# A change to a kernel

A Trainium2 kernel in raw Bass. Each change is traced through the code before it is run; then its result is given, and at the end why.

## The inputs

The reference program's inputs, by name, type and shape:

~~~text
x: float32 [4, 1024, 256]
ctx_1024: float32 [4, 154, 256]
mask_BxSxS2_if1: int32 [4, 1024, 154]
L0_attn_Wd_q_w: float32 [256, 128]
L0_attn_Wd_q_b: float32 [128]
L0_attn_Wu_q_w: float32 [128, 256]
L0_attn_Wu_q_b: float32 [256]
L0_attn_Wq_r_w: float32 [128, 256]
L0_attn_Wq_r_b: float32 [256]
L0_attn_Wk_r_w: float32 [256, 256]
L0_attn_Wk_r_b: float32 [256]
L0_attn_Wd_kv_w: float32 [256, 128]
L0_attn_Wd_kv_b: float32 [128]
L0_attn_Wu_k_w: float32 [128, 256]
L0_attn_Wu_k_b: float32 [256]
L0_attn_Wu_v_w: float32 [128, 256]
L0_attn_Wu_v_b: float32 [256]
L0_attn_Wo_w: float32 [256, 256]
L0_attn_Wo_b: float32 [256]
L0_xattn_W0: float32 [256, 256]
L0_xattn_b0: float32 [256]
L0_xattn_W1: float32 [256, 256]
L0_xattn_b1: float32 [256]
L0_xattn_W2: float32 [256, 256]
L0_xattn_b2: float32 [256]
L0_xattn_W3: float32 [256, 256]
L0_xattn_b3: float32 [256]
L0_ffn_choice_w: float32 [8, 256]
L0_ffn_w1: float32 [8, 256, 512]
L0_ffn_w2: float32 [8, 512, 256]
~~~

## The kernel

This version passes the check below. Parts that the changes do not touch are left out, as marked.

~~~python
from contextlib import ExitStack
import numpy as np
import concourse.bass as bass
from concourse import mybir
F32 = mybir.dt.float32
BF16 = mybir.dt.bfloat16
I32 = mybir.dt.int32
U32 = mybir.dt.uint32
ALU = mybir.AluOpType
ACT = mybir.ActivationFunctionType
AX = mybir.AxisListType
P = 128
B, S, D = 4, 1024, 256
H = 16
HD = D // H
SK = 154
SKR = SK - P
T = S // P
C = D // P
N = 512
HALVES = S // N
LAT = 128
E, F = 8, 512
CAP = S * 2 // E
EPS = 1e-5
TERMS = [(0, 0), (0, 1), (0, 2), (1, 0), (1, 1), (2, 0)]
KQ = HD * len(TERMS)
KM = KQ + 3
MASKED = -float(2 ** 120)
SCALE_SELF = float(1.0 / np.sqrt(np.float32(H + LAT + LAT)))
SCALE_CROSS = float(1.0 / np.sqrt(np.float32(HD)))
G = 2
TILES = G * HALVES
NG = H // G
V32 = 32
# ... lines 36 to 39 left out
FRONT = TURN_IN + TURN_CTX + LATENTS + [("q", "D")] * 8 + [("k", "D")] * 8 + VALUES
# ... lines 41 to 56 left out
FIRST, EACH, LAST = Plan(FRONT), Plan(MID + TURN_IN + TURN_CTX + LATENTS, WOVEN), Plan(MID, BACK)
class Place:
    def __init__(self, plan, b=0):
        self.plan, self.b, self.nth, self.waited = plan, b, plan.nth, {}
    def made(self, upto):
        before = 0 if self.plan is FIRST else self.b * len(EACH.items) + len(FRONT)
        return before + (upto + START)
    def taken(self, engine, upto):
        ahead = 10 ** 6
        before = (0 if self.plan is FIRST
                  else self.b * EACH.taken(engine, ahead) + FIRST.taken(engine, ahead))
        return before + (self.plan.taken(engine, upto) + START)
    def bank(self, idx):
        return (idx - self.plan.start[idx]) % 8
    def piece(self, i):
        name, n = (("q", 4 * (i // 2) + 2 + i % 2) if i < 4 else ("k", 4 * (i // 2 - 2) + 2 + i % 2) if i < 8
                   else ("kx", 0) if i == 8 else ("qx", i - 9))
        return self.nth(name, n)
# ... lines 75 to 93 stand in the diff
        if last <= st - LAG:
# ... lines 95 to 114 stand in the diff
COPIED = 16
BITS = 30
AT_ONCE = 2
TRIES = 2 ** AT_ONCE - 1
TURNS = BITS // AT_ONCE
COLS = 5
UNITS = 2 * B
ORDER_SELF = schedule(SM_SELF // NG, ST_SELF // NG, 12, TURN_SELF)
# ... lines 123 to 130 stand in the diff
SM_ALL, ST_ALL = SM_SELF + SM_CROSS, ST_SELF + ST_CROSS
def decoder_block(nc, a, out):
    ctx = ExitStack()
    with ctx:
        def sb(name, shape, dt=F32):
            return ctx.enter_context(nc.sbuf_tensor(name, shape, dt))
        def sem(name):
            return ctx.enter_context(nc.semaphore(name))
        def dram(name, shape, dt):
            return nc.dram_tensor(name, shape, dt, kind="Internal").ap()
        PS = ctx.enter_context(nc.psum_tensor("banks", [P, 8, N], F32))
        q_parts = dram("q_parts", (3, D, S), BF16)
        k_parts = dram("k_parts", (3, D, S), BF16)
        kx_parts = dram("kx_parts", (P, 3, C, SK), BF16)
# ... lines 145 to 147 left out
        identb = sb("identb", [P, P], BF16)
# ... lines 149 to 165 left out
        wch = sb("wch", [P, C, E])
# ... lines 167 to 169 left out
        oT = sb("oT", [P, NG, N])
        early = oT[:, :, :].rearrange("p g n -> p (g n)")
        mask_i = early[:, 0:T * SK].bitcast(I32).rearrange("p (t k) -> p t k", k=SK)
        xT = sb("xT", [P, C, S])
        cxT = sb("cxT", [P, C, SK])
        maskb = sb("maskb", [P, T, 160], BF16)
        pT = sb("pT", [P, RING_P, N])
        full, rest = pT[:, 4:6, :], pT[:, 6:8, :]
        ctkv = sb("ctkv", [P, S])
        z = sb("z", [P, T, D])
        iota_f = z[:, 0, :]
        part = sb("part", [P, RING, 3, N], BF16)
        qst = sb("qst", [P, H, S], BF16)
        kst = sb("kst", [P, H, S], BF16)
        kxst = sb("kxst", [P, H, 160], BF16)
# ... lines 185 to 192 stand in the diff
        rz = sb("rz", [P, 2, H])
        xb = sb("xb", [P, T, D])
        st6 = sb("st6", [P, T, 6])
        mv = sb("mv", [P, T, 2])
        ve = sb("ve", [P, T])
        rstd = sb("rstd", [P, T])
        lg = sb("lg", [P, T, E])
        lgm = sb("lgm", [P, T])
        lge = sb("lge", [P, T, E])
        lgs = sb("lgs", [P, T])
        prob = sb("prob", [P, T, B * E])
        room_k = kst[:, :, :].rearrange("p h n -> p (h n)").bitcast(F32)
        x = room_k[:, 0:T * D].rearrange("p (t d) -> p t d", d=D)
        xTf = room_k[:, T * D:2 * T * D].rearrange("p (c n) -> p c n", c=C)
        by_cos = room_k[:, 2 * T * D:2 * T * D + C * N].rearrange("p (c n) -> p c n", c=C)
        by_sin = room_k[:, 2 * T * D + C * N:2 * T * D + 2 * C * N].rearrange("p (c n) -> p c n", c=C)
        cx = room_k[:, 3 * T * D:3 * T * D + 2 * D].rearrange("p (t d) -> p t d", d=D)
        ctq = room_k[:, 3 * T * D + 2 * D:3 * T * D + 2 * D + S]
        q_room = qst[:, :, :].rearrange("p h n -> p (h n)").bitcast(F32)
        k_room = kst[:, :, :].rearrange("p h n -> p (h n)").bitcast(F32)
# ... lines 213 to 227 left out
        BE = B * E
# ... lines 229 to 240 left out
        step = tries(vroom((TRIES + 1) * BE))
# ... lines 242 to 290 left out
        s_mask = sem("mask_ready")
# ... lines 292 to 295 left out
        s_p4 = sem("parts_ready")
        s_pw = [sem(f"parts_stored{i}") for i in range(RING)]
        s_ql = [sem(f"q_stack_loaded{i}") for i in range(2)]
        s_kl = [sem(f"k_stack_loaded{i}") for i in range(2)]
        s_kx = sem("kx_stack_loaded")
# ... lines 301 to 306 stand in the diff
        s_st = sem("scores_ready")
        s_ex = sem("exp_ready")
        s_pu = sem("exp_used")
        s_ave = sem("values_taken")
        s_z = sem("stats_ready")
# ... lines 312 to 321 left out
        def wait_apart(eng, *waits):
            values = [v if isinstance(v, int) else eng.to_reg(v) for v in waits[1::2]]
            eng.wait_ge(s_id, 1)
            for semaphore, value in zip(waits[0::2], values):
                eng.wait_ge(semaphore, value)
        from_one = [s_xb, s_item, s_mask, s_p2, s_evd, s_eva, s_x2, s_nt, s_ne, s_gt, s_y, s_si, s_te, s_ye,
                    s_pk, s_pe2] + s_pw + s_nl
        @blk.sync
        def _(sp):
            for semaphore in from_one:
                sp.sem_inc(semaphore, START)
            def load_x(b):
                if not isinstance(b, int):
                    wait_apart(sp, s_pu, (b - 1) * ST_ALL + ST_SELF)
                sp.dma_start(x[:, :, :], ROWS_P(a["x"][bass.ds(b * S, S), :])).then_inc(s_x, 16)
                sp.dma_start(cx[:, 0, :], a["ctx"][bass.ds(b * SK, P), :]).then_inc(s_x, 16)
                sp.dma_start(cx[0:SKR, 1, :], a["ctx"][bass.ds(b * SK + P, SKR), :]).then_inc(s_x, 16)
# ... lines 339 to 367 left out
            def rows_of(parts, c, half):
                rows = parts.rearrange("k (h c d) n -> k c h d n", c=C, d=HD // C)
# ... lines 370 to 374 left out
            def load_minus_max(b, n, g):
                sp.wait_ge(s_ne, b * 2 * NG + n + 1 + START)
                for p in range(3):
                    sp.dma_start(qst[KQ + p:KQ + p + 1, g * G:(g + 1) * G, :],
                                 nmT[p * G:(p + 1) * G, n % 2, :]).then_inc(s_nl[n % 2], 16)
# ... lines 380 to 385 left out
            def store_keys(b):
# ... lines 387 to 390 left out
                sp.dma_start(kst[KQ:KM, :, :].rearrange("p h (a n) -> p (h a) n", n=P),
                             onesb[0:KM - KQ, :].rearrange("p (a n) -> p a n", a=1).to_broadcast(
                                 [KM - KQ, H * T, P])).then_inc(s_on, 16)
# ... lines 394 to 396 left out
                for c in range(C):
                    for t, term in enumerate(TERMS):
                        src = kx_parts[:, term[1], c, :].rearrange("(h d) n -> d h n", d=HD)
                        sp.dma_start(kxst[t * HD:(t + 1) * HD, c * 8:(c + 1) * 8, 0:SK], src).then_inc(s_kx, 16)
# ... lines 401 to 438 left out
            sp.wait_ge(s_pu, B * ST_ALL)
# ... lines 440 to 446 left out
            with sp.Fori(0, E // 2 - 1) as i:
                for half in range(2):
                    wait_apart(sp, s_y, i * UNITS + B * (half + 1) + START)
                    load_expert(i * 2 + 2 + half, half)
            def load_sum(b):
                sp.wait_ge(s_sc[b], E * 32 + COPIED)
# ... lines 453 to 464 left out
            sp.wait_ge(s_x2, B * 16 + START)
        @blk.gpsimd
        def _(pool):
            steps = [0]
            def link(ins):
                steps[0] += 1
                ins.then_inc(s_pool, 1)
                pool.wait_ge(s_pool, steps[0])
# ... lines 473 to 486 left out
            for tile in (V[:, :, :, :], Vx[:, :, :], Vr[:, :, :]):
                link(pool.memset(tile, 0.0))
            link(pool.memset(V[:, :, :, HD:HD + 1], 1.0))
            link(pool.memset(Vx[:, :, HD:HD + 1], 1.0))
            link(pool.memset(Vr[:, :, HD:HD + 1], 1.0))
            link(pool.memset(kxst[:, :, :], 1.0))
            link(pool.memset(kxst[0:KQ, :, SK:160], 0.0))
            pool.memset(maskb[:, :, SK:160], MASKED).then_inc(s_ms, 1)
            def split(b, i0, i1):
                for i in range(i0, i1 + 1):
                    if i < i1:
                        p, r, cols = i % 2, i % RING, C * SK if i == 8 else N
# ... lines 499 to 501 left out
                        pool.tensor_tensor(rest[:, p, 0:cols], full[:, p, 0:cols], part[:, r, 0, 0:cols],
                                           ALU.subtract).then_inc(s_p2, 1)
                    if i > i0:
                        i -= 1
                        p, r, cols = i % 2, i % RING, C * SK if i == 8 else N
# ... lines 507 to 512 stand in the diff
                    pool.wait_ge(s_z, b * 4 + n * 2 + half + 1)
                    pool.tensor_tensor(rstd[:, tiles], ve[:, tiles], mhalf[:, tiles], ALU.pow).then_inc(s_rs, 1)
            def residual(b):
                wait_apart(pool, s_xl, b * 16 + 16)
                pool.tensor_tensor(xb[:, :, :], xb[:, :, :], brow[:, 1:2, :].to_broadcast([P, T, D]),
                                   ALU.add).then_inc(s_xb, 1)
            def mask_bias(b):
                wait_apart(pool, s_mi, b * 16 + 16)
                pool.tensor_scalar(maskb[:, :, 0:SK], mask_i[:, :, :], 0.0, MASKED, ALU.is_equal,
                                   ALU.mult).then_inc(s_mask, 1)
            def batch(b, more):
                rsqrt(b, 0)
                pool.wait_ge(s_ln, b * 2 * T + T)
# ... lines 526 to 531 stand in the diff
                if more:
# ... lines 533 to 542 stand in the diff
            pool.wait_ge(s_x2, B * 16 + START)
            for b in range(B):
                rows = slice(b * S, (b + 1) * S)
                pool.dma_start(acc_rows[rows, :], x2_rows[rows, :]).then_inc(s_sc[b], COPIED)
            for b in range(B):
                pool.wait_ge(s_sc[b], COPIED)
# ... lines 549 to 560 left out
            def experts(i, last):
                for u in range(UNITS):
                    half, b = divmod(u, B)
# ... lines 564 to 566 left out
                    if more:
                        wait_apart(pool, s_gt, i * UNITS + u + 1 + START)
                        gather(b, 1 - half)
                    wait_apart(pool, s_ye, i * UNITS + u + 1 + START, s_sc[b], (i * 2 + half) * 32 + COPIED)
# ... lines 571 to 574 left out
            with pool.Fori(0, E // 2 - 1) as i:
                experts(i, False)
            experts(E // 2 - 1, True)
# ... lines 578 to 580 left out
        def _(act):
            def taken_before(at, idx):
                act.wait_ge(s_item, at.made(idx + 1))
            def copy_item(at, idx, dst, cols=N):
                taken_before(at, idx)
                act.activation(dst, PS[:, at.bank(idx), 0:cols], ACT.Copy).then_inc(s_eva, 1)
            def part1(at, b, i, cols):
                p, r = i % 2, i % RING
                act.wait_ge(s_evd, at.taken("D", at.piece(i) + 1))
                act.wait_ge(s_pw[r], 48 * (b * PIECES_OF[r] + (i // RING)) + START)
                act.activation(part[:, r, 0, 0:cols], full[:, p, 0:cols], ACT.Copy).then_inc(s_p1, 1)
            def part2(b, i, cols):
# ... lines 593 to 618 stand in the diff
                        part1(at, b, i, C * SK if i == 8 else N)
                    if i > i0:
                        part2(b, i - 1, C * SK if i == 9 else N)
            def turned_half(at, name):
                for n in (1, 3):
                    copy_item(at, at.nth(name, n), xT[:, n // 2, (n % 2) * N:(n % 2 + 1) * N])
            def logits_exp(b):
                act.wait_ge(s_ls, b + 1)
                act.activation(lge[:, :, :], lg[:, :, :], ACT.Exp).then_inc(s_le, 1)
            def rest_of_batch(b, more):
                at = Place(EACH if more else LAST, b)
                turned_half(at, "oT")
# ... lines 631 to 646 stand in the diff
            with act.Fori(0, E // 2) as i:
                for u in range(UNITS):
                    k = u % 2
                    act.wait_ge(s_y, i * UNITS + u - 1 + START)
                    for fh in range(2):
                        act.wait_ge(s_h, i * UNITS * 2 + 2 * u + fh + 1)
                        act.activation(hT[k][:, 2 * fh:2 * fh + 2, :].rearrange("p f j -> p (f j)"),
                                       PS[:, 2 + 2 * k + fh, :], ACT.Silu).then_inc(s_si, 1)
            for b in range(B):
                act.wait_ge(s_fb, b + 1)
                for t in range(T // 2, T):
# ... lines 658 to 665 stand in the diff
            def link(ins, how=wait):
                chain["steps"] += 1
                ins.then_inc(s_dve, 1)
                how(dve, s_dve, chain["before"] + chain["steps"])
            def ready(at, idx):
                dve.wait_ge(s_item, at.made(idx + 1))
            def copy_item(at, idx, dst, cols=N):
                ready(at, idx)
                dve.tensor_copy(dst, PS[:, at.bank(idx), 0:cols]).then_inc(s_evd, 1)
            def full_free(b, i):
                dve.wait_ge(s_p2, b * PIECES + max(0, i - 1) + START)
            def roped(at, b, i):
                half, name, c0 = i % 4 // 2, "qk"[i // 4], (2, 6)[i // 4]
                idx = at.nth(name, 4 * half)
                cols = slice(half * N, (half + 1) * N)
                dve.wait_ge(s_evd, at.taken("D", idx))
                for c in range(C):
                    ready(at, idx + c)
                    dve.scalar_tensor_tensor(out=by_cos[:, c, :], in0=PS[:, at.bank(idx + c), :],
                                             scalar=bcol[:, c0 + 2 + c:c0 + 3 + c], in1=cosT[:, cols],
                                             op0=ALU.add, op1=ALU.mult)
                    dve.scalar_tensor_tensor(out=by_sin[:, c, :], in0=PS[:, at.bank(idx + c), :],
# ... lines 688 to 690 left out
                dve.tensor_tensor(by_cos[:, 0, :], by_cos[:, 0, :], by_sin[:, 1, :], ALU.subtract)
                link(dve.tensor_tensor(by_cos[:, 1, :], by_cos[:, 1, :], by_sin[:, 0, :], ALU.add))
                for c in range(C):
                    full_free(b, i + c)
                    ready(at, idx + 2 + c)
                    dve.scalar_tensor_tensor(out=full[:, c, :], in0=PS[:, at.bank(idx + 2 + c), :],
                                             scalar=bcol[:, c0 + c:c0 + c + 1], in1=by_cos[:, c, :],
                                             op0=ALU.add, op1=ALU.add).then_inc(s_evd, 1)
            def attention(b, n0, g0, order, cross):
                sm_group = (SM_CROSS if cross else SM_SELF) // NG
                for what, n in order:
                    if what == "logits" and n == T - 1:
                        shift_logits(b - 1)
# ... lines 704 to 738 stand in the diff
                        dve.wait_ge(s_xb, b * 2 + 2 + START)
                    else:
                        dve.wait_ge(s_x2, b * 16 + START)
                        dve.wait_ge(s_xb, b * 2 + 1 + START)
                for n in range(n0, n1):
                    idx, (chunk, c) = at.nth(name, n), divmod(n, 4)
                    ready(at, idx)
                    heads = PS[:, at.bank(idx), :].rearrange("p (h a k) -> p a h k", a=HALVES, k=V32)
                    sums = rz[:, n % 2, :].rearrange("p (a h) -> p a h", a=HALVES)
                    link(dve.reciprocal(sums, heads[:, :, :, HD]))
                    for a in range(HALVES):
                        ins = dve.tensor_tensor(
                            z[:, a * 4 + c, chunk * P:(chunk + 1) * P].rearrange("p (h k) -> p h k", k=HD),
                            heads[:, a, :, 0:HD],
                            sums[:, a, :].rearrange("p (h k) -> p h k", k=1).to_broadcast([P, H // 2, HD]), ALU.mult)
                    ins.then_inc(s_evd, 1)
            def residual_sum(at, name, half, meanwhile=None):
                for k in (2 * half, 2 * half + 1):
                    idx = at.nth(name, k)
                    ready(at, idx)
                    dve.tensor_tensor(z[:, 2 * k:2 * k + 2, :],
                                      PS[:, at.bank(idx), :].rearrange("p (t d) -> p t d", t=2),
# ... lines 761 to 766 left out
                link(ins, wait_apart)
# ... lines 768 to 772 left out
            def normalise(b, n, half):
                dve.wait_ge(s_rs, b * 4 + n * 2 + half + 1)
                for t in range(4 * half, 4 * half + 4):
                    dve.tensor_scalar(z[:, t, :], z[:, t, :], mv[:, t, 0:1], rstd[:, t:t + 1],
                                      ALU.subtract, ALU.mult).then_inc(s_ln, 1)
# ... lines 778 to 792 left out
            def values(at, b):
# ... lines 794 to 805 left out
                for c in range(C):
                    ins = dve.tensor_scalar(full[:, 0, c * SK:(c + 1) * SK],
                                            PS[:, at.bank(idx), c * SK:(c + 1) * SK],
# ... lines 809 to 812 left out
                dve.tensor_tensor(Vx[:, :, 0:HD], PS[:, at.bank(idx), 0:D].rearrange("p (h d) -> p h d", d=HD),
# ... lines 814 to 816 left out
                for j in range(TILES):
                    rows = slice(V32 * j, V32 * j + SKR)
                    ins = dve.tensor_tensor(
                        Vr[rows, :, 0:HD],
                        PS[rows, at.bank(idx), 0:D].rearrange("p (g j d) -> p g j d", j=G, d=HD)[:, :, j // HALVES, :],
                        brow[rows, 2, :].rearrange("p (g j d) -> p g j d", j=G, d=HD)[:, :, j // HALVES, :], ALU.add)
# ... lines 823 to 829 stand in the diff
                                  ALU.subtract).then_inc(s_ls, 1)
            def softmax_experts(b):
                wait_apart(dve, s_le, b + 1)
                link(dve.tensor_reduce(lgs[:, :], lge[:, :, :], AX.X, ALU.add))
                link(dve.reciprocal(lgm[:, :], lgs[:, :]))
                link(dve.tensor_tensor(prob[:, :, bass.ds(b * E, E)], lge[:, :, :],
                                       lgm[:, :].rearrange("p (t e) -> p t e", e=1).to_broadcast([P, T, E]),
                                       ALU.mult))
            def rest_of_batch(b, more):
                at = Place(EACH if more else LAST, b)
                chain["before"], chain["steps"] = b * DVE_STEPS + FIRST_STEPS, 0
                heads_out(at, b, "o", 0, T)
                turned_half(at, "oT")
# ... lines 843 to 845 left out
                for half in range(2):
                    copy_item(at, at.nth("x1T", 2 * half), xT[:, 0, half * N:(half + 1) * N])
# ... lines 848 to 905 left out
            dve.wait_ge(s_pu, B * ST_ALL)
# ... lines 907 to 909 left out
            before = made[0]
            with dve.Fori(0, TURNS) as n:
# ... lines 912 to 914 left out
                dve.wait_ge(s_r, n * 3 + before + 1)
# ... lines 916 to 922 left out
                dve.wait_ge(s_r, n * 3 + before + 2)
                dve.tensor_reduce(thr, cand.rearrange("p j n -> p n j"), AX.X, ALU.max).then_inc(s_r, 1)
                dve.wait_ge(s_r, n * 3 + before + 3)
# ... lines 926 to 947 left out
            def choose(n, e, b):
                wait_apart(dve, s_pk, n - 1 + START)
# ... lines 950 to 953 left out
            def take_choice(e, half, link):
                wait_apart(dve, s_pk, (e + 1) * B + START)
                dve.tensor_copy(picked[:, :, :, :].rearrange("p b j c -> p (b j c)"),
                                PS[:, 1, 0:B * 2 * COLS]).then_inc(s_pe2, 1)
                dve.wait_ge(s_pe2, e + 1 + START)
# ... lines 959 to 967 left out
            def turned(n, k):
                dve.wait_ge(s_gt, n + 1 + START)
                dve.tensor_copy(xgT[k].rearrange("p c j -> p (c j)"), PS[:, 0, :]).then_inc(s_te, 1)
            def gated(n, e, b, half):
                wait_apart(dve, s_y, n + 1 + START, s_sc[b], e * 32 + COPIED)
# ... lines 973 to 986 left out
            before = made[0]
            def experts(i, last):
                linked = [0]
                def link_e(ins):
                    linked[0] += 1
                    ins.then_inc(s_r, 1)
                    dve.wait_ge(s_r, i * STEPS + before + linked[0])
# ... lines 994 to 1036 left out
        def _(pe):
            def wait_taken(at, engine, upto):
                count = at.plan.taken(engine, upto)
                if count > at.waited.get(engine, -1):
# ... lines 1041 to 1050 left out
            def turn_tokens(at, name, src, per_tile=None):
                for n in range(4):
                    idx = at.nth(name, n)
                    for k in range(4):
# ... lines 1055 to 1057 left out
                        if k == 0:
                            ps = item(at, idx)
                        ins = pe.transpose(ps[:, k * P:(k + 1) * P], src[:, t, (n // 2) * P:(n // 2 + 1) * P],
                                           ident[:, :])
                    ins.then_inc(s_item, 1)
            def turn_normalised(at, b, name, n):
                for k in range(4):
                    half, chunk = divmod(k, 2)
                    idx = at.nth(name, k)
                    ps = item(at, idx)
                    if chunk == 0:
                        pe.wait_ge(s_ln, (b * 2 + n) * T + 4 * (half + 1))
                    for t in range(4):
                        ins = pe.transpose(ps[:, t * P:(t + 1) * P], z[:, 4 * half + t, chunk * P:(chunk + 1) * P],
                                           ident[:, :])
                    ins.then_inc(s_item, 1)
            def project(at, idx, w, rhs, half, m, cols=N):
                ps = item(at, idx)
                for c in range(C):
                    ins = pe.matmul(ps[:, 0:cols], w[:, c, m * P:(m + 1) * P], rhs[:, c, half * N:half * N + cols],
                                    start=(c == 0), stop=(c == C - 1))
                ins.then_inc(s_item, 1)
            def attention(b, n0, u0, g0, order, cross):
# ... lines 1081 to 1086 stand in the diff
                    elif what == "smax":
                        g, k = divmod(n, sm_group)
                        if k == 0 and g * G % 8 == 0:
                            if cross:
                                pe.wait_ge(s_mask, b + 1 + START)
                                pe.wait_ge(s_ql[g * G // 8], b * 192 + 192)
                                pe.wait_ge(s_kx, b * 192 + 192)
# ... lines 1094 to 1121 stand in the diff
                    elif what == "st":
                        g, k = divmod(n, per)
                        head, half = g * G + k % TILES // HALVES, k % HALVES
                        cols = slice(half * N, (half + 1) * N)
                        if k == 0:
                            if not cross and g == 0:
# ... lines 1128 to 1138 stand in the diff
                                            qst[0:KM, head, cols], start=True, stop=True)
                        elif k < TILES:
                            for t in range(4):
                                pe.matmul(ps[:, t * P:(t + 1) * P], maskb[:, 4 * half + t, 0:P], identb[:, :],
                                          start=(t == 0), stop=False, skip_group_check=True)
                            ins = pe.matmul(ps, kxst[0:KM, head, 0:P], qst[0:KM, head, cols],
                                            start=False, stop=True, skip_group_check=True)
                        else:
# ... lines 1147 to 1153 stand in the diff
                                              tile_position=(0, V32 * j))
                                ins = pe.matmul(rows, kxst[0:KM, head, P:P + V32], qst[0:KM, head, cols],
                                                start=False, stop=True, skip_group_check=True,
                                                tile_position=(0, V32 * j))
                        ins.then_inc(s_st, 1)
                    else:
                        g, k = divmod(n, per)
# ... lines 1161 to 1169 stand in the diff
                                            start=(kc == 0), stop=(kc == T - 1), tile_position=(0, V32 * j),
                                            skip_group_check=True)
                        elif k < TILES:
                            ins = pe.matmul(av[V32 * k:V32 * (k + 1), :], Vx[:, g * G + k // HALVES, :], pT[:, n % RING_P, :],
                                            start=True, stop=False, tile_position=(0, V32 * k),
                                            skip_group_check=True)
                        else:
                            for j in range(TILES):
                                rows = slice(V32 * j, V32 * j + SKR)
                                ins = pe.matmul(av[V32 * j:V32 * (j + 1), :], Vr[rows, g, :], pT[rows, n % RING_P, :],
                                                start=False, stop=True, skip_group_check=True,
                                                tile_position=(V32 * j, V32 * j))
                        ins.then_inc(s_pu, 1)
            def close_stage(b, cross):
                pe.wait_ge(s_smu, b * SM_ALL + (SM_ALL if cross else SM_SELF))
                pe.wait_ge(s_ex, b * ST_ALL + (ST_ALL if cross else ST_SELF))
                pe.wait_ge(s_ave, b * 2 * NG + (2 if cross else 1) * NG)
                pe.wait_ge(s_ne, b * 2 * NG + (2 if cross else 1) * NG + START)
            def o_tiles(at, name, n0, n1):
                for n in range(n0, n1):
                    idx, (chunk, c) = at.nth(name, n), divmod(n, 4)
                    ps = item(at, idx)
# ... lines 1192 to 1198 left out
            def output(at, t_name, y_name, w):
                taken_upto(at, at.nth(t_name, 3) + 1)
                for k in range(4):
                    idx = at.nth(y_name, k)
                    ps = item(at, idx)
# ... lines 1204 to 1211 left out
            def turn_ctx(at):
                ps = item(at, at.nth("ctxT"))
# ... lines 1214 to 1237 left out
            def values(at):
                for k in range(4):
                    ps = item(at, at.nth("v", k))
                    for t in (2 * k, 2 * k + 1):
                        ins = pe.matmul(ps[:, (t % 2) * D:(t % 2 + 1) * D], ctkv[:, t * P:(t + 1) * P], wuv[:, :],
                                        start=True, stop=True)
                    ins.then_inc(s_item, 1)
                ps = item(at, at.nth("kx"))
                taken_upto(at, at.nth("ctxT") + 1)
                for m in range(C):
                    for c in range(C):
                        ins = pe.matmul(ps[:, m * SK:(m + 1) * SK], w1x[:, c, m * P:(m + 1) * P], cxT[:, c, :],
                                        start=(c == 0), stop=(c == C - 1))
                ins.then_inc(s_item, 1)
                ps = item(at, at.nth("vx"))
                for c in range(C):
                    ins = pe.matmul(ps[:, 0:D], cxT[:, c, 0:P], w2x[:, c, :], start=(c == 0), stop=(c == C - 1))
                ins.then_inc(s_item, 1)
                ps = item(at, at.nth("vxr"))
                for j in range(TILES):
                    for c in range(C):
                        ins = pe.matmul(ps[V32 * j:V32 * j + SKR, 0:D], cxT[:, c, P:SK], w2x[:, c, :],
                                        start=(c == 0), stop=(c == C - 1), tile_position=(0, V32 * j),
                                        skip_group_check=True)
# ... lines 1262 to 1268 stand in the diff
            def self_attention(at, b, order):
                taken_upto(at, len(at.plan.items))
                attention(b, 0, 0, 0, order, False)
                close_stage(b, False)
            def rest_of_batch(b, more):
                at = Place(EACH if more else LAST, b)
                o_tiles(at, "o", 0, T)
                turn_heads(at, "o", "oT")
                output(at, "oT", "y", wo)
                turn_normalised(at, b, "x1T", 0)
                for i in range(4):
                    if i < 2:
                        taken_upto(at, at.nth("x1T", 2 * i + 1) + 1)
                    project(at, at.nth("qx", i), w0, xT, i % 2, i // 2)
# ... lines 1283 to 1287 left out
                attention(b, SM_SELF, ST_SELF, NG, ORDER_CROSS, True)
# ... lines 1289 to 1328 left out
            def prefix(src):
                for t in range(T):
                    ps = PS[:, 1, t * BE:(t + 1) * BE]
# ... lines 1332 to 1346 left out
            def pick(n, e, b):
                wait_apart(pe, s_oh, n + 1)
                if b == 0:
                    pe.wait_ge(s_pe2, e + START)
# ... lines 1351 to 1357 left out
            def turn_rows(n, e, b):
                pe.wait_ge(s_g[b], e * 32 + 32)
                pe.wait_ge(s_te, n + START)
# ... lines 1361 to 1365 left out
            def hidden(n, turn, u, first_unit=False):
                k, half = u % 2, u // B
                if u % B == 0:
                    pe.wait_ge(s_we[half], turn * 32 + 32)
                pe.wait_ge(s_te, n + 1 + START)
                if not first_unit:
                    pe.wait_ge(s_si, (n - 1) * 2 + START)
# ... lines 1373 to 1379 left out
            def expert_out(i, u):
                k, half = u % 2, u // B
                pe.wait_ge(s_si, i * UNITS * 2 + 2 * u + 2 + START)
                pe.wait_ge(s_ye, i * UNITS + u - 1 + START)
# ... lines 1384 to 1408 left out
def host_arrays(i):
# ... lines 1410 to 1413 left out
    order = np.concatenate([np.arange(0, D, 2), np.arange(1, D, 2)])
# ... lines 1415 to 1447 left out
~~~

## The check

Each version is built for the chip and then run in the instruction-level simulator with its race detector on. The run must end, and the outputs must be finite and agree with the reference within bounds. A version can fail by a data race, a semaphore race, a deadlock, NaN or inf, wrong values, a read of memory that it has not written, or a refusal by the build. The simulator fills memory that was never written with NaN and refuses most reads of bytes that still belong to an earlier tile. The race detector takes semaphore waits and drains, with what follows from them, as order. Queue order serves between TensorE's matmuls and transposes, except in the row-tile case below; on another engine it does not order a compute instruction's write after an earlier compute instruction's read, whatever the distance. It also counts as data races, when nothing orders them, two engines on one PSUM bank and 32-partition quadrant, reads included; two matmuls from different row tiles of one tiling mode into one bank and quadrant; and two Pool instructions in which different Q7 cores both read or both write the same 16 partitions, the cores being counted from each operand's start partition. A wait on an engine's compute instruction covers its earlier compute instructions. Most reads of SBUF or PSUM bytes last written under another tensor's name are refused, padding included.

## Change 1, to the kernel above

~~~diff
--- before.py
+++ after.py
@@ -75,19 +75,23 @@
 PIECES = 13
 RING = 4
 PIECES_OF = [len(range(i, PIECES, RING)) for i in range(RING)]
-SM_SELF, SM_CROSS = H * T * HALVES, H * 3
+SM_SELF, SM_CROSS = H * T, H * 2
 ST_SELF, ST_CROSS = NG * HALVES * T * G, NG * (TILES + 1)
-LAG = 2
+LAG = 3
+EMPTIED = 5
 RING_P = 8
+AV_BANK = 7
+def burst_end(av, st_group):
+    return av + min(TILES, st_group - av % st_group) - 1
 def schedule(sm_group, st_group, lead, turn):
-    order, av = [], 0
-    total = NG * st_group + sm_group + lead
-    for k in range(total):
-        if k < NG * sm_group:
-            order.append(("smax", k))
-        if k >= sm_group + turn and (k - turn) % sm_group == 0 and (k - turn) // sm_group <= NG:
-            order.append(("turn", (k - turn) // sm_group - 1))
-        st = k - sm_group - lead
+    order, av, sm = [], 0, 0
+    for k in range((NG + 1) * st_group + lead):
+        while sm < NG * sm_group and sm * st_group < (k + 1) * sm_group:
+            order.append(("smax", sm))
+            sm += 1
+        if k >= st_group + turn and (k - turn) % st_group == 0 and (k - turn) // st_group <= NG:
+            order.append(("turn", (k - turn) // st_group - 1))
+        st = k - st_group - lead
         if st >= 0:
             order.append(("st", st))
         last = burst_end(av, st_group)
@@ -95,20 +99,18 @@
             order += [("av", n) for n in range(av, last + 1)]
             av = last + 1
     return order + [("av", n) for n in range(av, NG * st_group)]
-def burst_end(av, st_group):
-    return av + min(TILES, st_group - av % st_group) - 1
 def score_banks(order):
     last_max = max(n for n, (what, _) in enumerate(order) if what == "smax")
-    banks, before, free = [], [], [3, 4]
-    had = {}
+    held, free = {}, [4, 5, 6]
+    banks, before = {}, {}
     for n, (what, unit) in enumerate(order):
-        if what == "st":
-            if n > last_max and len(free) == 2:
-                free = [0, 1, 2] + free
-            banks.append(free.pop(0))
-            free.append(banks[-1])
-            before.append(had.get(banks[-1]))
-            had[banks[-1]] = unit
+        if what in ("st", "turn"):
+            if n > last_max and len(free) == 3:
+                free = [0, 1, 2, 3] + free
+            bank = free.pop(0)
+            free.append(bank)
+            banks[what, unit], before[what, unit] = bank, held.get(bank)
+            held[bank] = (what, unit)
     return banks, before
 TURN_SELF, TURN_CROSS = 3, 4
 START = 2
@@ -123,8 +125,8 @@
 ORDER_NEXT = []
 for step in ORDER_SELF:
     ORDER_NEXT.append(step)
-    if step[0] == "smax" and step[1] % 3 == 2 and step[1] < 3 * T:
-        ORDER_NEXT.append(("logits", step[1] // 3))
+    if step[0] == "smax" and step[1] % 2 == 1 and step[1] < 2 * T:
+        ORDER_NEXT.append(("logits", step[1] // 2))
 ORDER_CROSS = schedule(SM_CROSS // NG, ST_CROSS // NG, 18, TURN_CROSS)
 BANKS_SELF, BEFORE_SELF = score_banks(ORDER_SELF)
 BANKS_CROSS, BEFORE_CROSS = score_banks(ORDER_CROSS)
@@ -185,8 +187,7 @@
         V = sb("V", [P, T, H, V32])
         Vx = sb("Vx", [P, H, V32])
         Vr = sb("Vr", [P, NG, V32])
-        mh = sb("mh", [P, 2, T, G, HALVES])
-        nmf = sb("nmf", [P, T, G])
+        nmf = sb("nmf", [P, 2, G, T])
         nmr = sb("nmr", [P, T, G])
         nmp = sb("nmp", [P, 2, T, 3 * G], BF16)
         nmT = sb("nmT", [3 * G, 2, S], BF16)
@@ -301,6 +302,7 @@
         s_sm = sem("max_scores_ready")
         s_smu = sem("max_scores_used")
         s_nm = sem("minus_max_ready")
+        s_np = sem("minus_max_split_step")
         s_nt = sem("minus_max_turned")
         s_ne = sem("minus_max_rows_ready")
         s_nl = [sem(f"minus_max_loaded{i}") for i in range(2)]
@@ -507,6 +509,21 @@
                         pool.wait_ge(s_p3, b * PIECES + i + 1)
                         pool.tensor_tensor(part[:, r, 2, 0:cols], rest[:, p, 0:cols], part[:, r, 1, 0:cols],
                                            ALU.subtract).then_inc(s_p4, 1)
+            def split_max(b, n0, g0, sm_group):
+                for g in range(NG):
+                    m = g0 + g
+                    p, steps = m % 2, (b * 2 * NG + m) * 3
+                    minus = nmf[:, p, :, :].rearrange("p g t -> p t g")
+                    wait_apart(pool, s_smu, b * SM_ALL + n0 + (g + 1) * sm_group,
+                               s_nt, b * 2 * NG + max(0, m - 1) + START)
+                    pool.tensor_copy(nmp[:, p, :, 0:G], minus).then_inc(s_np, 1)
+                    pool.wait_ge(s_np, steps + 1)
+                    pool.tensor_tensor(nmr[:, :, :], minus, nmp[:, p, :, 0:G], ALU.subtract).then_inc(s_np, 1)
+                    wait_apart(pool, s_np, steps + 2)
+                    pool.tensor_copy(nmp[:, p, :, G:2 * G], nmr[:, :, :]).then_inc(s_np, 1)
+                    pool.wait_ge(s_np, steps + 3)
+                    pool.tensor_tensor(nmp[:, p, :, 2 * G:3 * G], nmr[:, :, :], nmp[:, p, :, G:2 * G],
+                                       ALU.subtract).then_inc(s_nm, 1)
             def rsqrt(b, n):
                 for half in range(2):
                     tiles = slice(half * T // 2, (half + 1) * T // 2)
@@ -526,6 +543,7 @@
                 pool.tensor_tensor(xb[:, :, :], z[:, :, :], brow[:, 3:4, :].to_broadcast([P, T, D]),
                                    ALU.add).then_inc(s_xb, 1)
                 split(b, 9, 13)
+                split_max(b, SM_SELF, NG, SM_CROSS // NG)
                 if more:
                     split(b + 1, 0, 8)
                 rsqrt(b, 1)
@@ -533,10 +551,12 @@
                     split(b + 1, 8, 9)
                     mask_bias(b + 1)
                     residual(b + 1)
+                    split_max(b + 1, 0, 0, SM_SELF // NG)
             pool.wait_ge(s_wb, 160)
             split(0, 0, 9)
             mask_bias(0)
             residual(0)
+            split_max(0, 0, 0, SM_SELF // NG)
             with pool.Fori(0, B - 1) as b:
                 batch(b, True)
             batch(B - 1, False)
@@ -593,26 +613,32 @@
                 p = i % 2
                 act.wait_ge(s_p2, b * PIECES + i + 1 + START)
                 act.activation(part[:, i % RING, 1, 0:cols], rest[:, p, 0:cols], ACT.Copy).then_inc(s_p3, 1)
-            def attention(b, n0, units, scale):
+            def attention(b, n0, g0, units, order, banks, scale):
                 per = units // NG
-                banks = BANKS_CROSS if n0 else BANKS_SELF
-                for n in range(units + LAG + 1):
-                    if n < units:
+                def empty(m):
+                    k = m // per
+                    act.wait_ge(s_pu, b * ST_ALL + n0 + m + 1)
+                    if n0 == 0 and k == 0:
+                        act.wait_ge(s_mask, b + 1 + START)
+                    act.activation(oT[:, k, :], PS[:, AV_BANK, :], ACT.Copy).then_inc(s_ave, 1)
+                for what, n in order:
+                    if what == "st":
                         act.wait_ge(s_st, b * ST_ALL + n0 + n + 1)
                         if n == 4:
                             act.wait_ge(s_p4, b * PIECES + (PIECES if n0 else 9))
                         if n0 + n >= RING_P:
                             act.wait_ge(s_pu, b * ST_ALL + n0 + n - RING_P + 1)
-                        act.activation(pT[:, n % RING_P, :], PS[:, banks[n], :], ACT.Exp,
+                        act.activation(pT[:, n % RING_P, :], PS[:, banks[what, n], :], ACT.Exp,
                                        scale=scale).then_inc(s_ex, 1)
-                    m = n - LAG - 1
-                    if m >= 0 and m % per == per - 1:
-                        k = m // per
-                        act.wait_ge(s_pu, b * ST_ALL + n0 + m + 1)
-                        if n0 == 0 and k == 0:
-                            act.wait_ge(s_mask, b + 1 + START)
-                        act.activation(oT[:, k, :], PS[:, 5 + k % 2, :],
-                                       ACT.Copy).then_inc(s_ave, 1)
+                        if n >= EMPTIED and (n - EMPTIED) % per == per - 1:
+                            empty(n - EMPTIED)
+                    elif what == "turn":
+                        m = g0 + n
+                        act.wait_ge(s_nt, b * 2 * NG + m + 1 + START)
+                        act.wait_ge(s_nl[m % 2], 48 * (b * NG + m // 2) + START)
+                        act.activation(nmT[:, m % 2, :], PS[0:3 * G, banks[what, n], :].bitcast(BF16),
+                                       ACT.Copy).then_inc(s_ne, 1)
+                empty(units - 1)
             def parts(at, b, i0, i1):
                 for i in range(i0, i1 + 1):
                     if i < i1:
@@ -631,16 +657,16 @@
                 for half in range(2):
                     copy_item(at, at.nth("x1T", 2 * half + 1), xT[:, 1, half * N:(half + 1) * N])
                 parts(at, b, 9, 13)
-                attention(b, ST_SELF, ST_CROSS, SCALE_CROSS)
+                attention(b, ST_SELF, NG, ST_CROSS, ORDER_CROSS, BANKS_CROSS, SCALE_CROSS)
                 if more:
                     parts(at, b + 1, 0, 8)
                 if more:
                     parts(at, b + 1, 8, 9)
                 logits_exp(b)
                 if more:
-                    attention(b + 1, 0, ST_SELF, SCALE_SELF)
+                    attention(b + 1, 0, 0, ST_SELF, ORDER_SELF, BANKS_SELF, SCALE_SELF)
             parts(Place(FIRST), 0, 0, 9)
-            attention(0, 0, ST_SELF, SCALE_SELF)
+            attention(0, 0, 0, ST_SELF, ORDER_SELF, BANKS_SELF, SCALE_SELF)
             with act.Fori(0, B - 1) as b:
                 rest_of_batch(b, True)
             rest_of_batch(B - 1, False)
@@ -658,8 +684,8 @@
                     ins = act.activation(fin[b][:, t, :], fin[b][:, t, :], ACT.Identity,
                                          bias=fshift[:, b, t:t + 1], scale=frstd[:, b, t:t + 1])
                 ins.then_inc(s_fl, 1)
-        FIRST_STEPS = 4 + NG * 4
-        DVE_STEPS = FIRST_STEPS + NG * 3 + 2 * (T + 4) + 4
+        FIRST_STEPS = 4
+        DVE_STEPS = FIRST_STEPS + 2 * (T + 4) + 4
         @blk.vector
         def _(dve):
             chain = {"before": 0, "steps": 0}
@@ -704,35 +730,21 @@
                     if what == "smax":
                         if order is ORDER_NEXT and n == sm_group - 1:
                             softmax_experts(b - 1)
+                        g, k = divmod(n, sm_group)
+                        m = g0 + g
+                        if k == 0 and not (m < 2 and order is ORDER_SELF):
+                            dve.wait_ge(s_nm, b * 2 * NG + m - 1)
                         dve.wait_ge(s_sm, b * SM_ALL + n0 + n + 1)
-                        g, k = divmod(n, sm_group)
+                        scores = PS[:, 2 * (n % 2):2 * (n % 2) + 2, :]
                         if cross:
-                            j, t0, nt = k // 3, 3 * (k % 3), min(3, T - 3 * (k % 3))
-                            dve.tensor_reduce(nmf[:, t0:t0 + nt, j:j + 1],
-                                              PS[:, n % 3, 0:nt * SK].rearrange("p (t k) -> p t k", k=SK),
+                            j, u = divmod(k, 2)
+                            dve.tensor_reduce(nmf[:, m % 2, j, 4 * u:4 * u + 4].rearrange("p (a t) -> p a t", a=2),
+                                              scores[:, :, 0:2 * SK].rearrange("p a (t k) -> p a t k", k=SK),
                                               AX.X, ALU.max, negate=True).then_inc(s_smu, 1)
                         else:
-                            j, t, half = k // (T * HALVES), k // HALVES % T, k % HALVES
-                            dve.tensor_reduce(mh[:, 0, t, j, half:half + 1], PS[:, n % 3, :],
-                                              AX.X, ALU.max).then_inc(s_smu, 1)
-                        if k == sm_group - 1:
-                            p = (g0 + g) % 2
-                            dve.wait_ge(s_smu, b * SM_ALL + n0 + n + 1)
-                            if not cross:
-                                link(dve.tensor_reduce(nmf[:, :, :], mh[:, 0, :, :, :], AX.X, ALU.max,
-                                                          negate=True))
-                            dve.wait_ge(s_nt, b * 2 * NG + max(0, g0 + g - 1) + START)
-                            link(dve.tensor_copy(nmp[:, p, :, 0:G], nmf[:, :, :]))
-                            link(dve.tensor_tensor(nmr[:, :, :], nmf[:, :, :], nmp[:, p, :, 0:G],
-                                                      ALU.subtract))
-                            link(dve.tensor_copy(nmp[:, p, :, G:2 * G], nmr[:, :, :]))
-                            dve.tensor_tensor(nmp[:, p, :, 2 * G:3 * G], nmr[:, :, :], nmp[:, p, :, G:2 * G],
-                                              ALU.subtract).then_inc(s_nm, 1)
-                    elif what == "turn":
-                        dve.wait_ge(s_nt, b * 2 * NG + g0 + n + 1 + START)
-                        m = g0 + n
-                        dve.wait_ge(s_nl[m % 2], 48 * (b * NG + m // 2) + START)
-                        dve.tensor_copy(nmT[:, m % 2, :], PS[0:3 * G, 7, :].bitcast(BF16)).then_inc(s_ne, 1)
+                            j, t = divmod(k, T)
+                            dve.tensor_reduce(nmf[:, m % 2, j, t:t + 1], scores.rearrange("p a n -> p (a n)"),
+                                              AX.X, ALU.max, negate=True).then_inc(s_smu, 1)
             def heads_out(at, b, name, n0, n1):
                 if n0 == 0:
                     if name == "ox":
@@ -823,7 +835,7 @@
                 ins.then_inc(s_evd, 1)
             def shift_logits(b):
                 wait_apart(dve, s_lo, b + 1)
-                lgp = PS[:, 6, 0:T * E].rearrange("p (t e) -> p t e", e=E)
+                lgp = PS[:, AV_BANK, 0:T * E].rearrange("p (t e) -> p t e", e=E)
                 link(dve.tensor_reduce(lgm[:, :], lgp, AX.X, ALU.max))
                 dve.tensor_tensor(lg[:, :, :], lgp,
                                   lgm[:, :].rearrange("p (t e) -> p t e", e=1).to_broadcast([P, T, E]),
@@ -1081,6 +1093,14 @@
                 sm_group = (SM_CROSS if cross else SM_SELF) // NG
                 per = (ST_CROSS if cross else ST_SELF) // NG
                 banks, before = (BANKS_CROSS, BEFORE_CROSS) if cross else (BANKS_SELF, BEFORE_SELF)
+                def bank_free(what, n):
+                    if before[what, n] is None:
+                        if banks[what, n] < 4:
+                            pe.wait_ge(s_smu, b * SM_ALL + n0 + (SM_CROSS if cross else SM_SELF))
+                    elif before[what, n][0] == "st":
+                        pe.wait_ge(s_ex, b * ST_ALL + u0 + before[what, n][1] + 1)
+                    else:
+                        pe.wait_ge(s_ne, b * 2 * NG + g0 + before[what, n][1] + 1 + START)
                 for what, n in order:
                     if what == "logits":
                         logits(n, b - 1)
@@ -1094,28 +1114,30 @@
                             else:
                                 pe.wait_ge(s_ql[g * G // 8], b * 192 + 96)
                                 pe.wait_ge(s_kl[g * G // 8], b * 96 + 96)
-                        if n >= 3:
-                            pe.wait_ge(s_smu, b * SM_ALL + n0 + n - 2)
-                        ps = PS[:, n % 3, :]
+                        if n >= 2:
+                            pe.wait_ge(s_smu, b * SM_ALL + n0 + n - 1)
+                        pair = PS[:, 2 * (n % 2):2 * (n % 2) + 2, :]
                         if cross:
-                            h, t0 = g * G + k // 3, 3 * (k % 3)
-                            nt = min(3, T - t0)
-                            pe.matmul(ps[:, 0:nt * SK], identb[:, :], maskb[:, t0:t0 + nt, 0:SK],
-                                      start=True, stop=False, skip_group_check=True)
-                            for t in range(t0, t0 + nt):
-                                ins = pe.matmul(ps[:, (t - t0) * SK:(t - t0 + 1) * SK],
-                                                qst[0:KQ, h, t * P:(t + 1) * P], kxst[0:KQ, h, 0:SK],
-                                                start=False, stop=(t == t0 + nt - 1), skip_group_check=True)
+                            h, u = g * G + k // 2, k % 2
+                            for a in range(2):
+                                t0, ps = 4 * u + 2 * a, pair[:, a, :]
+                                pe.matmul(ps[:, 0:2 * SK], identb[:, :], maskb[:, t0:t0 + 2, 0:SK],
+                                          start=True, stop=False, skip_group_check=True)
+                                for t in range(t0, t0 + 2):
+                                    ins = pe.matmul(ps[:, (t - t0) * SK:(t - t0 + 1) * SK],
+                                                    qst[0:KQ, h, t * P:(t + 1) * P], kxst[0:KQ, h, 0:SK],
+                                                    start=False, stop=(t == t0 + 1), skip_group_check=True)
                         else:
-                            h, t, half = g * G + k // (T * HALVES), k // HALVES % T, k % HALVES
-                            ins = pe.matmul(ps, qst[0:KQ, h, t * P:(t + 1) * P],
-                                            kst[0:KQ, h, half * N:(half + 1) * N], start=True, stop=True)
+                            h, t = g * G + k // T, k % T
+                            for half in range(HALVES):
+                                ins = pe.matmul(pair[:, half, :], qst[0:KQ, h, t * P:(t + 1) * P],
+                                                kst[0:KQ, h, half * N:(half + 1) * N], start=True, stop=True)
                         ins.then_inc(s_sm, 1)
                     elif what == "turn":
                         m = g0 + n
                         pe.wait_ge(s_nm, b * 2 * NG + m + 1)
-                        pe.wait_ge(s_ne, b * 2 * NG + m + START)
-                        rows = PS[0:3 * G, 7, :].bitcast(BF16)
+                        bank_free(what, n)
+                        rows = PS[0:3 * G, banks[what, n], :].bitcast(BF16)
                         for t in range(T):
                             ins = pe.transpose(rows[:, t * P:(t + 1) * P], nmp[:, m % 2, t, :], identb[:, :])
                         ins.then_inc(s_nt, 1)
@@ -1128,11 +1150,9 @@
                                 pe.wait_ge(s_on, b * 16 + 16)
                             m = g0 + g
                             pe.wait_ge(s_nl[m % 2], 48 * (b * NG + m // 2 + 1) + START)
-                        if before[n] is not None:
-                            pe.wait_ge(s_ex, b * ST_ALL + u0 + before[n] + 1)
-                        elif banks[n] < 3:
-                            pe.wait_ge(s_smu, b * SM_ALL + n0 + (SM_CROSS if cross else SM_SELF))
-                        ps = PS[:, banks[n], :]
+                        bank_free(what, n)
+                        bank = banks[what, n]
+                        ps = PS[:, bank, :]
                         if not cross:
                             kc = k // TILES
                             ins = pe.matmul(ps, kst[0:KM, head, kc * P:(kc + 1) * P],
@@ -1147,7 +1167,7 @@
                             for j in range(TILES):
                                 head, half = g * G + j // HALVES, j % HALVES
                                 cols = slice(half * N, (half + 1) * N)
-                                rows = PS[V32 * j:V32 * (j + 1), banks[n], :]
+                                rows = PS[V32 * j:V32 * (j + 1), bank, :]
                                 for t in range(4):
                                     pe.matmul(rows[:, t * P:(t + 1) * P], maskb[:, 4 * half + t, P:P + V32],
                                               identb[:, :], start=(t == 0), stop=False, skip_group_check=True,
@@ -1161,9 +1181,9 @@
                         if k % TILES == 0:
                             made = b * ST_ALL + u0 + burst_end(n, per) + 1
                             (wait_apart if cross and k == TILES else wait)(pe, s_ex, made)
-                        if k == 0 and g >= 2:
-                            pe.wait_ge(s_ave, b * 2 * NG + (NG if cross else 0) + g - 1)
-                        av = PS[:, 5 + g % 2, :]
+                        if k == 0 and g >= 1:
+                            pe.wait_ge(s_ave, b * 2 * NG + (NG if cross else 0) + g)
+                        av = PS[:, AV_BANK, :]
                         if not cross:
                             kc, j = divmod(k, TILES)
                             ins = pe.matmul(av[V32 * j:V32 * (j + 1), :], V[:, kc, g * G + j // HALVES, :], pT[:, n % RING_P, :],
@@ -1262,7 +1282,7 @@
                 ins.then_inc(s_item, 1)
             def logits(t, b):
                 for c in range(C):
-                    ins = pe.matmul(PS[:, 6, t * E:(t + 1) * E], xT[:, c, t * P:(t + 1) * P], wch[:, c, :],
+                    ins = pe.matmul(PS[:, AV_BANK, t * E:(t + 1) * E], xT[:, c, t * P:(t + 1) * P], wch[:, c, :],
                                     start=(c == 0), stop=(c == C - 1))
                 if t == T - 1:
                     ins.then_inc(s_lo, 1)
~~~

### Trace

1. The diff in order:
 - Constants: `SM_SELF, SM_CROSS` become 128 and 32; `LAG = 3`, `EMPTIED = 5`, `AV_BANK = 7`; `schedule` paces on `st` units.
 - `score_banks`: `st` and `turn` share banks 4, 5, 6, joined later by 0 to 3.
 - `ORDER_NEXT`: logits are interleaved every 2 `smax` units instead of every 3.
 - Buffers: `mh` goes, `nmf` becomes `[P, 2, G, T]`; semaphore `s_np` is added.
 - Pool: new `split_max`, called in `batch` and before the loop.
 - ACT: `attention` walks `order`, empties bank 7 into `oT`, copies `nmT`.
 - `FIRST_STEPS` and `DVE_STEPS` shrink.
 - DVE: `smax` reduces two banks at once; the split and turn blocks leave; `shift_logits` reads bank 7.
 - PE: `bank_free`, paired `smax`, `turn` in rotating banks, `av` and logits in bank 7.

2. Sizes. Self: `sm_group` = 128 // 8 = 16 and `st_group` = 256 // 8 = 32. Cross: 32 // 8 = 4 and 40 // 8 = 5. In self, `sm * 32 < (k + 1) * 16` gives smax 0 at k = 0, smax 1 at k = 2, smax 15 at k = 30. Turn 0 comes at k = 35 and st 0 at k = 44, so each turn follows its group's maxima and precedes its st units. In cross, turn 0 is at k = 9 and st 0 at k = 23. Both sequences hold.

3. Score banks. Do the smax pairs collide with others? Pairs are banks 0-1 and 2-3; PE waits `s_smu` at `n0 + n - 1`, so smax 2 waits for the reduction of smax 0. Banks 0 to 3 join only past `last_max`, and there `bank_free` waits for all of `s_smu`. A reused bank waits `s_ex` for a former st or `s_ne` for a former turn. The bank conflict question closes on those waits.

4. Bank 7. Does av of group 1 block PE before ACT can empty group 0? av 32 has burst end 35 and is ordered at st 38. ACT calls `empty(31)` after exp 36, which needs st 36 (already issued) and `s_pu` of 29 (av 28, already issued). PE then waits `s_ave` at g = 1. In cross, av 5 is ordered at st 11 and `empty(4)` follows exp 9. No cycle arises here.

5. Pool split. `nmf[:, m % 2]` is rewritten by DVE only after `s_nm` reaches `m - 1`, that is, after split m - 2. For m below 2 in the first batch there is no earlier split. `nmp` reuse waits `s_nt` for turn m - 2. `nmr` is rewritten at the next group only after a wait on that group's first `s_np` step, which covers the previous group's last read of it. The Trainium skill says GPSIMD cannot access PSUM; every operand of `split_max` is SBUF, so it is legal, and all start on partition 0 so each core keeps its own 16 partitions.

6. Logits in bank 7. Can av 0 of the next batch overwrite logits that `shift_logits` still reads? av 0 is ordered at st 6, k = 50, where smax 25 has been issued and has waited `s_smu` of 24 in the batch. In DVE's order smax 23 comes after the logits item, so that count covers the read. The order holds provided DVE gets that far.

7. DVE in `ORDER_NEXT`, the item sequence by hand. The new rule is `step[1] % 2 == 1 and step[1] < 2 * T`, with `("logits", step[1] // 2)` appended after the smax step. With T = 8: smax 1 is followed by logits 0, smax 3 by logits 1, and so on to smax 15 followed by logits 7. Under the old rule logits 7 followed smax 23.
   DVE acts on two of these items. `if what == "logits" and n == T - 1: shift_logits(b - 1)` fires at logits 7, right after smax 15. `if order is ORDER_NEXT and n == sm_group - 1: softmax_experts(b - 1)` fires at the start of smax item `sm_group - 1`. With the old `sm_group` of 256 // 8 = 32 that was smax 31, after logits 7. With the new value 16 it is smax 15, ahead of logits 7.

8. Can `softmax_experts(b - 1)` proceed at that point? Take b = 1. Its first line is `wait_apart(dve, s_le, b + 1)` called with 0, so `s_le` must reach 1. The printed increment of `s_le` is ACT's `logits_exp`: `act.wait_ge(s_ls, b + 1)`, here 1, then the Exp with `.then_inc(s_le, 1)`. `s_ls` is incremented by the last instruction of `shift_logits(0)`, which DVE reaches only two items later. So DVE waits for ACT, ACT waits for DVE's own later instruction.
   Does another path raise either count? `s_ls` and `s_le` count one per batch, as the waits `b + 1` show, and neither is in `from_one`, so there is no START offset. For batch 0 both are 0. The waits cannot be met.

9. Do other engines free DVE? PE, after its smax 15, issues logits 7 and raises `s_lo`; smax 16 needs `s_smu` of 15 in the batch, which is met, but smax 17 needs 16, which smax 15 on DVE never supplies. Pool's `split_max` group 0 needs 16 too. ACT sits in `logits_exp`, before its `attention(b + 1, ...)`. Every engine stops. The link counts in `FIRST_STEPS = 4` and `DVE_STEPS` do not enter: they count links, not this order.

10. Could batch 0 fail earlier? Batch 0 uses `ORDER_SELF`, which has no logits and no softmax. Its new accesses were closed in steps 3 to 5. The reduction input of two banks, `scores.rearrange("p a n -> p (a n)")`, is contiguous, and 2 * SK = 308 columns fit a 512-column bank in cross. The ACT copy of `nmT` waits `s_nt` and `s_nl`. Nothing found there precedes the stall.

11. Forecast: the first batch's self attention and cross attention should run, and then, in the next batch's self attention, DVE stops at smax 15 in `softmax_experts` while the `shift_logits` it depends on stands behind it in the same stream. That holds on every schedule, since it follows from program order on DVE and ACT. A deadlock is expected.

Verdict before the run: it deadlocks (chance of passing: 3 in 100).

### Result

The version deadlocked.

~~~text
DeadlockException: Deadlock detected!
simulate(): machine quiescent with 11 timeline(s) still parked — deadlock:
  Core 0: DVE waits for ACT, ACT waits for DVE.
  The program has branches, so an instruction said to be still to come may never run.
  Core 0: DVE is stuck at I-6178 (TensorReduce, kernel.py:845): logits_exp (Sem180) is 0 and must be >= 1. ACT I-3286 (Activation, kernel.py:653) would add 1, but ACT is stuck at it; 1 more instruction would add to it.
  Core 0: ACT is stuck at I-3286 (Activation, kernel.py:653): logits_shifted (Sem179) is 0 and must be >= 1. DVE I-6206 (TensorTensor, kernel.py:840) would add 1, but comes 12 instructions after I-6178, where DVE is stuck; 1 more instruction would add to it.
  Core 0: SP is stuck at I-577 (DMACopy, kernel.py:380): minus_max_rows_ready (Sem168) is 18 and must be >= 19. ACT I-2881 (Activation, kernel.py:639) adds 1 on each pass of its loop, and ACT is stuck in that loop at I-3286; 23 more instructions would add to it.
  Core 0: PE is stuck at I-10864 (Matmult, kernel.py:1133): max_scores_used (Sem164) is 175 and must be >= 176. D
~~~

## Trying a fix

Steps 7 to 9 found this fault: Sem180 is `s_le` at 0 for `softmax_experts(0)`, Sem179 is `s_ls` at 0 for `logits_exp(0)`, and PE's 175 of 176 is 160 + 15 against smax 17's wait. The softmax trigger must follow `shift_logits`; `3 * T - 1` restores its former gap.

~~~diff
--- before.py
+++ after.py
@@ -729,5 +729,5 @@
                         shift_logits(b - 1)
                     if what == "smax":
-                        if order is ORDER_NEXT and n == sm_group - 1:
+                        if order is ORDER_NEXT and n == 3 * T - 1:
                             softmax_experts(b - 1)
                         g, k = divmod(n, sm_group)
~~~

Logits 7 still follows smax 15, so DVE shifts there, ACT takes its Exp, and `softmax_experts` waits only at smax 23. The four links keep their order and number. Smax 15 now completes, freeing PE and Pool. Av 0 still waits for 24 reductions, which come after the shift. The main risk is a fault in later batches or the left-out tail that the stall hid. Chance of passing: 85 in 100.

The patched version passed the check.

The run confirms that the trigger at smax 23 ends the cycle; the patched version was not run on a chip. It cures the fault and keeps the paired maxima. It gives up the softmax at smax 15; a denser logits rule in `ORDER_NEXT` was another place to mend, but it was not run. The forecast's "24 reductions, which come after the shift" is wrong: smax 0 to 15 come before it, smax 16 to 23 after.

## Why change 1 failed

The rule comes from the code and the message: an engine runs its stream in order, so it cannot meet a wait that depends on its own later instruction, even through another engine. In the passing kernel logits 7 followed smax 23, ahead of the trigger at smax 31, and that order protected it. A chip would hang too (not run): the Trainium skill's page on debugging hangs names unsatisfiable semaphore waits as a cause.

The trace in hindsight. Steps 7 and 8 decided it, and step 9's account of smax 17 is borne out by the result.

Step 8 is false in "DVE reaches only two items later": logits 7 is appended directly after smax 15, so it is one item later, as step 7 has it.

The result settles that batch 0's self and cross attention ran through, as steps 10 and 11 expected; the stuck softmax is batch 0's own. The patched version settles the doubts of steps 3 to 6 for the simulator only. Steps 7 to 10 took it that batch 0 walks `ORDER_SELF` and later batches `ORDER_NEXT`, though the calls that pass these on DVE and PE stand in left-out lines; the message, with DVE stuck in `softmax_experts` and `shift_logits` still to come, bears this out.

To carry over. When a change alters unit counts in an interleaved order, recompute each position test such as `n == sm_group - 1` and check on that engine that the step producing a waited-for value, through other engines, still comes before the wait.
